# Moving the second-half bias add from the Vector engine to GpSimd, folding 1/127 into the row-maximum mask, and lengthening the pipeline tail by one step

A Trainium2 kernel in raw Bass, reviewed for correctness before it was run.

## The reference

~~~python
import numpy as np
import jax
import jax.numpy as jnp
def _softmax(x, axis=-1):
    return jax.nn.softmax(x, axis=axis)
def _gelu(x):
    return jax.nn.gelu(x, approximate=True)
def _silu(x):
    return jax.nn.silu(x)
def _sigmoid(x):
    return jax.nn.sigmoid(x)
def _layernorm(x, axis=-1, eps=1e-05):
    m = jnp.mean(x, axis=axis, keepdims=True)
    v = jnp.var(x, axis=axis, keepdims=True)
    return (x - m) / jnp.sqrt(v + eps)
def _scatter_add(tgt, idx, src, axis=0):
    return tgt.at[idx].add(src)
def _segment_sum(src, seg, n):
    return jax.ops.segment_sum(src, seg, n)
kernel_name = 'mk_adaln_ffn_d1_seqx_r4_39654d'
def setup_inputs(seed: int=0):
    np.random.seed(seed)
    _w = jnp.asarray
    def _rec_inputs():
        import jax
        import jax.numpy as jnp
        _rk = jax.random.key(seed)
        x = -0.000125 + 0.9999 * jax.random.normal(jax.random.fold_in(_rk, 1), (64, 64, 1024), jnp.float32)
        _lenS = 64 - jax.random.randint(jax.random.fold_in(_rk, 7), (64,), 0, max(1, 64 // 4) + 1, jnp.int32)
        _lenS2 = 64 - jax.random.randint(jax.random.fold_in(_rk, 8), (64,), 0, max(1, 64 // 4) + 1, jnp.int32)
        cond_128 = 0.0061147 + 1.02565 * jax.random.normal(jax.random.fold_in(_rk, 11), (64, 128), jnp.float32)
        fside_S_0 = -0.022604 + 0.987366 * jax.random.normal(jax.random.fold_in(_rk, 12), (64,), jnp.float32)
        return (x, cond_128, fside_S_0)
    x, cond_128, fside_S_0 = _rec_inputs()
    def _L0_cond_setup():
        import jax, jax.numpy as jnp
        import numpy as np
        from jax import lax
        N, C_IN, L = (32, 64, 1024)
        C_OUT, K, GROUPS = (64, 9, 4)
        C_DIM, PAD, STRIDE = (128, 4, 1)
        key = jax.random.key(seed)
        k1, k2, k3, k4, k5 = jax.random.split(key, 5)
        x = jax.random.normal(k1, (N, C_IN, L), dtype=jnp.float32)
        c = jax.random.normal(k2, (N, C_DIM), dtype=jnp.float32)
        weight = jax.random.normal(k3, (C_OUT, C_IN // GROUPS, K), dtype=jnp.float32)
        c_weight = jax.random.normal(k4, (C_OUT, C_DIM), dtype=jnp.float32)
        bias = jax.random.normal(k5, (C_OUT,), dtype=jnp.float32)
        return {'x': x, 'c': c, 'weight': weight, 'c_weight': c_weight, 'bias': bias}
    _L0_cond_all = _L0_cond_setup()
    _L0_cond_in = {k: v for k, v in _L0_cond_all.items() if k in ('weight', 'c_weight')}
    del _L0_cond_all
    def _L0_ffn_setup():
        import jax, jax.numpy as jnp
        import numpy as np
        def _fake_quant(x, bits, axis):
            bound = float(2 ** (bits - 1) - 1)
            absmax = jax.lax.stop_gradient(jnp.max(jnp.abs(x), axis=axis, keepdims=True))
            scale = absmax / bound
            scale = jnp.where(scale == 0.0, jnp.ones_like(scale), scale)
            s = x / scale
            clipped = jnp.clip(s, -bound, bound)
            rounded = clipped + jax.lax.stop_gradient(jnp.round(clipped) - clipped)
            return rounded * scale
        key = jax.random.key(seed)
        k1, k2, k3 = jax.random.split(key, 3)
        B, S, D, F = (4, 512, 1024, 1024)
        x = jax.random.normal(k1, (B, S, D), dtype=jnp.float32)
        kernel = jax.random.normal(k2, (D, F), dtype=jnp.float32) / np.sqrt(D)
        bias = jax.random.normal(k3, (F,), dtype=jnp.float32) * 0.01
        return {'x': x, 'kernel': kernel, 'bias': bias}
    _L0_ffn_all = _L0_ffn_setup()
    _L0_ffn_in = {k: v for k, v in _L0_ffn_all.items() if k in ('kernel', 'bias')}
    del _L0_ffn_all
    return {'x': x, 'cond_128': cond_128, 'fside_S_0': fside_S_0, 'L0_cond_weight': _L0_cond_in['weight'], 'L0_cond_c_weight': _L0_cond_in['c_weight'], 'L0_ffn_kernel': _L0_ffn_in['kernel'], 'L0_ffn_bias': _L0_ffn_in['bias']}
def reference(x, cond_128, fside_S_0, L0_cond_weight, L0_cond_c_weight, L0_ffn_kernel, L0_ffn_bias):
    import jax
    import jax.numpy as jnp
    def _L0_cond_ref(x, c, weight, c_weight, bias):
        import jax, jax.numpy as jnp
        import numpy as np
        from jax import lax
        N, C_IN, L = (32, 64, 1024)
        C_OUT, K, GROUPS = (64, 9, 4)
        C_DIM, PAD, STRIDE = (128, 4, 1)
        out = lax.conv_general_dilated(x, weight, window_strides=(STRIDE,), padding=[(PAD, PAD)], dimension_numbers=('NCH', 'OIH', 'NCH'), feature_group_count=GROUPS)
        ctx = jnp.einsum('nd,od->no', c, c_weight)
        out = out + ctx[:, :, None] + bias[None, :, None]
        return out
    def _L0_ffn_ref(x, kernel, bias):
        import jax, jax.numpy as jnp
        import numpy as np
        def _fake_quant(x, bits, axis):
            bound = float(2 ** (bits - 1) - 1)
            absmax = jax.lax.stop_gradient(jnp.max(jnp.abs(x), axis=axis, keepdims=True))
            scale = absmax / bound
            scale = jnp.where(scale == 0.0, jnp.ones_like(scale), scale)
            s = x / scale
            clipped = jnp.clip(s, -bound, bound)
            rounded = clipped + jax.lax.stop_gradient(jnp.round(clipped) - clipped)
            return rounded * scale
        xq = _fake_quant(x, bits=8, axis=-1)
        kq = _fake_quant(kernel, bits=8, axis=0)
        y = jnp.einsum('bsd,df->bsf', xq, kq)
        bq16 = _fake_quant(bias, bits=16, axis=-1)
        y = y + bq16[None, None, :]
        out = _fake_quant(y, bits=8, axis=-1)
        return out
    x = x + _L0_ffn_ref(_L0_cond_ref(x, cond_128, L0_cond_weight, L0_cond_c_weight, fside_S_0), L0_ffn_kernel, L0_ffn_bias)
    return x
_drawn_inputs = setup_inputs
def setup_inputs(seed=0):
    import zlib
    import numpy as np
    out = dict(_drawn_inputs(seed))
    spreads = {}
    factors = {'L0_ffn_bias': 52.705}
    for name, (base, spread) in spreads.items():
        noise = np.random.default_rng([zlib.crc32(name.encode()), seed]).standard_normal(out[name].shape)
        drawn = base * np.exp(spread * noise) if base else spread * noise
        out[name] = jnp.asarray(drawn.astype(out[name].dtype))
    for name, factor in factors.items():
        out[name] = (out[name] * factor).astype(out[name].dtype)
    return out
~~~

## The kernel before

This version passed the check below.

~~~python
from contextlib import ExitStack
import concourse.bass as bass
from concourse import mybir
ALU = mybir.AluOpType
ACT = mybir.ActivationFunctionType
F32 = mybir.dt.float32
F32R = mybir.dt.float32r
BF16 = mybir.dt.bfloat16
I16 = mybir.dt.int16
AX_X = mybir.AxisListType.X
P = 128
N, C, L = 64, 64, 1024
GROUPS, TAPS, C_DIM = 4, 9, 128
CG = C // GROUPS
Q = P // CG
BLOCKS = L // Q
WIN = BLOCKS + 1
PAD = TAPS // 2
NS = P // CG
TILES = N // NS * GROUPS
F = 1024
HALF = 512
NH = HALF // BLOCKS
JH = HALF // P
TINY = 2.0 ** -126
LAG = (2, 4)
TAIL = LAG[1] + 1
XWIN, XSPLIT, LEVELS, YRING, ORING, RSRING = 4, 3, 6, 5, 5, 8
KB = F // P
K_INT = 4
ACT_K = (1, 3)
DVE_K = (0, 2, 4, 5, 6, 7)
WARM = 2
LAST = TILES - 1
def build(nc, xw, xr, wt, cond_t, cw_t, cond_bias, ker, bias, out):
    with ExitStack() as ctx:
        def sb(name, shape, dt):
            return ctx.enter_context(nc.sbuf_tensor(name, shape, dt))
        def ps(name, shape, dt=F32):
            return ctx.enter_context(nc.psum_tensor(name, shape, dt))
        def sem(name):
            return ctx.enter_context(nc.semaphore(name))
        ident = sb("ident", [P, P], F32)
        ident_b = sb("ident_b", [P, P], BF16)
        ones = sb("ones", [P, P], F32)
        mask = sb("mask", [P, NS], F32)
        same = sb("same", [P, CG], F32)
        same_b = sb("same_b", [P, Q, CG], F32)
        warm = sb("warm", [P, 2], F32)
        select = sb("select", [P, N], F32R)
        w_raw = sb("w_raw", [P, 2, Q, GROUPS, CG], F32)
        w_hi = sb("w_hi", [P, 2, GROUPS, Q, CG], F32R)
        w_lo = sb("w_lo", [P, 2, GROUPS, Q, CG], F32R)
        condt = sb("condt", [C_DIM, N], F32)
        cond2 = sb("cond2", [C_DIM, 2, N], F32)
        cwt = sb("cwt", [C_DIM, C], F32)
        cbias = sb("cbias", [1, C], F32)
        ctx_r = sb("ctx_r", [P, C], F32R)
        ctx2 = sb("ctx2", [P, GROUPS, Q, CG], F32R)
        k_raw = sb("k_raw", [P, KB, Q * P], F32)
        k_max = sb("k_max", [P, KB], F32)
        k_scale = sb("k_scale", [P, KB], F32)
        k_inv = sb("k_inv", [P, KB], F32)
        k_int = sb("k_int", [P, K_INT, Q * P], I16)
        k_scale_b = sb("k_scale_b", [P, F], F32)
        kq = sb("kq", [P, Q, F], BF16)
        b_row = sb("b_row", [P, F], F32)
        b_stat = sb("b_stat", [P, 4], F32)
        b_int = sb("b_int", [P, F], I16)
        bq = sb("bq", [P, F], F32)
        xwin = sb("xwin", [P, XWIN, NS * WIN], F32)
        x_hi = sb("x_hi", [P, XSPLIT, NS, WIN], F32R)
        x_lo = sb("x_lo", [P, XSPLIT, NS, WIN], F32R)
        col_max = sb("col_max", [P, 2, NS, Q], F32)
        scale8 = sb("scale8", [P, 2, NS], F32)
        inv8 = sb("inv8", [P, 2, NS], F32)
        picked = sb("picked", [P, 2, NS], F32)
        row_scale = sb("row_scale", [P, RSRING], F32)
        a_int = sb("a_int", [P, 2, NS * BLOCKS], I16)
        a_t = sb("a_t", [P, LEVELS, Q, NS, CG], BF16)
        y = sb("y", [P, YRING, F], F32)
        y_max = sb("y_max", [P, 2], F32)
        y_scale = sb("y_scale", [P, 2], F32)
        y_inv = sb("y_inv", [P, 2], F32)
        y_int = sb("y_int", [P, 2, F], I16)
        o_sb = sb("o_sb", [P, ORING, F], F32)
        conv_ps = ps("conv_ps", [P, 2, 2, HALF])
        dense_ps = ps("dense_ps", [P, 2, HALF])
        small_ps = ps("small_ps", [P, HALF])
        spread_ps = small_ps[:, 0:NS * Q]
        cmax_ps = small_ps[:, NS * Q:NS * Q + NS]
        rmax_ps = small_ps[:, NS * Q + NS:NS * Q + 2 * NS]
        turn_ps = ps("turn_ps", [P, NS, P], I16)
        s = {name: sem(name) for name in (
            "cond_in", "b_in", "ones_made", "ident_made", "ident_b_made", "warm_made",
            "mask_made", "same_made", "same_b_made", "select_made", "cond_made", "ctx_mm",
            "ctx_rounded", "ctx_made", "w_hi_made", "w_lo_made",
            "k_max_made", "k_scale_made", "k_inv_made", "k_rounded_dve", "k_rounded_act",
            "k_turned", "k_taken", "b_max_made", "b_scale_made", "b_inv_made",
            "b_rounded", "b_made",
            "hi_made", "lo_made", "conv_made", "col_max_made", "col_max_masked",
            "max_spread", "row_max_made", "scale_made", "picked_made", "inv_made", "a_rounded", "a_rounded_dve", "a_turned",
            "a_made", "dense_made0", "dense_made1", "scaled0", "scaled1", "biased0", "biased1",
            "y_max_made", "y_scale_made", "y_inv_made", "y_rounded", "y_dequantised", "o_made", "last_rounded", "last_made")}
        w_in = [sem(f"w_in{i}") for i in range(2)]
        xwin_in = [sem(f"xwin_in{i}") for i in range(XWIN)]
        k_in = [sem(f"k_in{i}") for i in range(KB // 2)]
        x_in = [sem(f"x_in{i}") for i in range(ORING)]
        stored = [sem(f"stored{i}") for i in range(ORING)]
        def conv_cols(at):
            return conv_ps[:, at].rearrange("p h (n b) -> p (h n) b", b=BLOCKS)
        block = ctx.enter_context(nc.Block())
        def wait(eng, name, value):
            if value > 0:
                eng.wait_ge(s[name] if isinstance(name, str) else name, value)
        def there(t):
            return 0 <= t < TILES
        def half(h):
            return slice(h * HALF, (h + 1) * HALF)
        def nth(t, ring):
            return 16 * (t // ring + 1)
        def k_bank(user):
            return dense_ps[:, user % 2 if user < 5 else 1, :]
        K_USERS = (0, 1, 2, 3, "scale0", 4, 5, 6, 7, "scale1")
        def k_taken_of(what):
            return K_USERS.index(what) + 1 if what in K_USERS else 0
        @block.sync
        def _(sp):
            def load_k(pair):
                sp.dma_start(k_raw[:, 2 * pair:2 * pair + 2, :],
                             ker[2 * pair:2 * pair + 2].rearrange("f p d -> p f d")
                             ).then_inc(k_in[pair], 16)
            def load_xwin(t):
                wait(sp, "lo_made", t - XWIN + 1)
                sp.dma_start(xwin[:, t % XWIN, :], xw[t]).then_inc(xwin_in[t % XWIN], 16)
            for ch in range(2):
                sp.dma_start(w_raw[:, ch].rearrange("p q g o -> p (q g o)"), wt[ch]
                             ).then_inc(w_in[ch], 16)
            load_xwin(0)
            load_k(0)
            load_k(1)
            load_xwin(1)
            load_k(2)
            load_k(3)
            load_xwin(2)
            sp.dma_start(b_row[:], bias.partition_broadcast(P)).then_inc(s["b_in"], 16)
            load_xwin(3)
            def load_x(t):
                at = t % ORING
                if t >= ORING:
                    sp.wait_ge(stored[at], nth(t - ORING, ORING))
                sp.dma_start(o_sb[:, at, :], xr[t]).then_inc(x_in[at], 16)
            def store(t):
                sp.wait_ge(s["o_made"], t + 1)
                sp.dma_start(out[t], o_sb[:, t % ORING, :]).then_inc(stored[t % ORING], 16)
            def store_last():
                for h in range(2):
                    sp.wait_ge(s["last_made"], h + 1)
                    sp.dma_start(out[LAST][:, half(h)], o_sb[:, LAST % ORING, half(h)]
                                 ).then_inc(stored[LAST % ORING], 16)
            for k in range(1, TILES + TAIL + 1):
                if XWIN <= k + XWIN - 1 < TILES:
                    load_xwin(k + XWIN - 1)
                if there(k - TAIL + 2):
                    load_x(k - TAIL + 2)
                if 0 <= k - TAIL - 1 < LAST:
                    store(k - TAIL - 1)
            store_last()
            for at in range(ORING):
                sp.wait_ge(stored[at], nth(LAST - (LAST - at) % ORING, ORING)
                           + 16 * (at == LAST % ORING))
        @block.gpsimd
        def _(pool):
            pool.memset(ones[:], 1.0).then_inc(s["ones_made"], 1)
            pool.wait_ge(s["ones_made"], 1)
            pool.affine_select(out=ident[:], in_=ones[:], compare_op=ALU.is_equal, fill=0.0,
                               base=0, pattern=[[-1, P]], channel_multiplier=1
                               ).then_inc(s["ident_made"], 1)
            def split_w(ch):
                pool.wait_ge(s["w_hi_made"], ch + 1)
                pool.tensor_tensor(w_lo[:, ch], w_raw[:, ch].rearrange("p q g o -> p g q o"),
                                   w_hi[:, ch].bitcast(F32), ALU.subtract
                                   ).then_inc(s["w_lo_made"], 1)
            def split(t):
                wait(pool, "hi_made", t + 1)
                wait(pool, "conv_made", t - XSPLIT + 1)
                at = t % XSPLIT
                pool.tensor_tensor(x_lo[:, at].rearrange("p n b -> p (n b)"),
                                   xwin[:, t % XWIN, :],
                                   x_hi[:, at].bitcast(F32).rearrange("p n b -> p (n b)"),
                                   ALU.subtract).then_inc(s["lo_made"], 1)
            def add_x(t):
                at = t % ORING
                wait(pool, "y_dequantised", t + 1)
                pool.wait_ge(x_in[at], nth(t, ORING))
                pool.tensor_tensor(o_sb[:, at, :], y[:, t % YRING, :], o_sb[:, at, :], ALU.add
                                   ).then_inc(s["o_made"], 1)
            for ch in range(2):
                split_w(ch)
            for t in range(2):
                split(t)
            for k in range(TILES + TAIL):
                if there(k + 2):
                    split(k + 2)
                if 0 <= k - TAIL < LAST:
                    add_x(k - TAIL)
        @block.scalar
        def _(act):
            act.dma_start(condt[:], cond_t).then_inc(s["cond_in"], 16)
            act.dma_start(cwt[:], cw_t).then_inc(s["cond_in"], 16)
            act.dma_start(cbias[:], cond_bias.unsqueeze(0)).then_inc(s["cond_in"], 16)
            act.wait_ge(s["ones_made"], 1)
            act.activation(warm[:], ones[:, 0:2], ACT.Copy, scale=ones[:, 2:3]
                           ).then_inc(s["warm_made"], 1)
            act.wait_ge(s["ident_made"], 1)
            act.copy(ident_b[:], ident[:]).then_inc(s["ident_b_made"], 1)
            for part in range(2):
                rows = slice(part * N, (part + 1) * N)
                act.copy(select[rows, :], ident[rows, rows]).then_inc(s["select_made"], 1)
            act.wait_ge(s["cond_in"], 48)
            act.copy(cond2[:], condt[:].unsqueeze(1).to_broadcast([C_DIM, 2, N])
                     ).then_inc(s["cond_made"], 1)
            for ch in range(2):
                act.wait_ge(w_in[ch], 16)
                act.copy(w_hi[:, ch], w_raw[:, ch].rearrange("p q g o -> p g q o")
                         ).then_inc(s["w_hi_made"], 1)
            def round_x(t):
                wait(act, xwin_in[t % XWIN], nth(t, XWIN))
                wait(act, "conv_made", t - XSPLIT + 1)
                wait(act, "lo_made", t - XSPLIT + 1)
                act.copy(x_hi[:, t % XSPLIT].rearrange("p n b -> p (n b)"),
                         xwin[:, t % XWIN, :]).then_inc(s["hi_made"], 1)
            def k_round(fb):
                act.wait_ge(s["k_inv_made"], fb // 2 + 1)
                act.activation(k_int[:, fb % K_INT], k_raw[:, fb, :], ACT.Copy,
                               scale=k_inv[:, fb:fb + 1]).then_inc(s["k_rounded_act"], 1)
            def k_take(user):
                act.wait_ge(s["k_turned"], user + 1)
                what = K_USERS[user]
                if what in ("scale0", "scale1"):
                    ins = act.copy(k_scale_b[:, half(int(what[-1]))], k_bank(user))
                else:
                    ins = act.copy(kq[:, :, what * P:(what + 1) * P],
                                   k_bank(user).bitcast(I16).rearrange("b (q f) -> b q f", q=Q))
                ins.then_inc(s["k_taken"], 1)
            def bias_levels():
                act.wait_ge(s["b_inv_made"], 1)
                act.activation(b_int[:], b_row[:], ACT.Copy, scale=b_stat[:, 2:3]
                               ).then_inc(s["b_rounded"], 1)
                act.wait_ge(s["b_rounded"], 1)
                act.activation(bq[:], b_int[:], ACT.Copy, scale=b_stat[:, 1:2]
                               ).then_inc(s["b_made"], 1)
            def take_levels(t):
                wait(act, "a_turned", t + 1)
                wait(act, "dense_made0", t - LEVELS + 1)
                wait(act, "dense_made1", t - LEVELS + 1)
                act.copy(a_t[:, t % LEVELS].rearrange("b q j o -> b j q o"),
                         turn_ps[:].rearrange("b j (q o) -> b j q o", q=Q)
                         ).then_inc(s["a_made"], 1)
            def round_levels(t):
                at = t % 2
                wait(act, "inv_made", t + 1)
                wait(act, "a_turned", t - 1)
                for n in range(NS // 2, NS):
                    ins = act.activation(a_int[:, at, n * BLOCKS:(n + 1) * BLOCKS],
                                         conv_cols(at)[:, n, :], ACT.Copy,
                                         scale=inv8[:, at, n:n + 1])
                ins.then_inc(s["a_rounded"], 1)
            def quantise(t):
                wait(act, "y_inv_made", t + 1)
                wait(act, "y_dequantised", t - 1)
                act.activation(y_int[:, t % 2], y[:, t % YRING, :], ACT.Copy,
                               scale=y_inv[:, t % 2:t % 2 + 1]).then_inc(s["y_rounded"], 1)
                wait(act, "y_rounded", t + 1)
                act.activation(y[:, t % YRING, :], y_int[:, t % 2], ACT.Copy,
                               scale=y_scale[:, t % 2:t % 2 + 1]).then_inc(s["y_dequantised"], 1)
            def quantise_last():
                at = LAST % 2
                wait(act, "y_inv_made", LAST + 1)
                wait(act, "y_dequantised", LAST - 1)
                for h in range(2):
                    act.activation(y_int[:, at, half(h)], y[:, LAST % YRING, half(h)], ACT.Copy,
                                   scale=y_inv[:, at:at + 1]).then_inc(s["last_rounded"], 1)
            round_x(0)
            k_round(1)
            k_take(0)
            k_take(1)
            round_x(1)
            for k in range(TILES + TAIL - 1):
                if k == 2:
                    take_levels(1)
                    k_take(5)
                    k_take(6)
                    round_x(4)
                    bias_levels()
                elif k == 3:
                    k_take(7)
                    k_take(8)
                    take_levels(2)
                    round_x(5)
                else:
                    if k == 4:
                        k_take(9)
                    if there(k - 1):
                        take_levels(k - 1)
                    if there(k + 2):
                        round_x(k + 2)
                if k == 0:
                    k_round(3)
                    k_take(2)
                    k_take(3)
                    k_take(4)
                if there(k - TAIL):
                    quantise(k - TAIL)
                if there(k):
                    round_levels(k)
            quantise_last()
        @block.tensor
        def _(pe):
            def warm_up():
                for i in range(WARM):
                    pe.matmul(dense_ps[:, 1, :].rearrange("p (i f) -> p i f", f=P), ident[:],
                              ident[:].unsqueeze(1).to_broadcast([P, JH, P]),
                              start=True, stop=True)
            pe.wait_ge(s["ident_made"], 1)
            warm_up()
            pe.wait_ge(s["cond_made"], 1)
            pe.matmul(small_ps[:, 0:C], cond2[:].rearrange("d p n -> d (p n)"), cwt[:],
                      start=True, stop=False)
            pe.matmul(small_ps[:, 0:C], ones[0:1, :], cbias[:], start=False, stop=True
                      ).then_inc(s["ctx_mm"], 1)
            warm_up()
            def conv(t):
                at, g, n0 = t % 2, t % GROUPS, t // GROUPS * NS
                x_at = t % XSPLIT
                wait(pe, "a_rounded_dve", t - 1)
                wait(pe, "a_rounded", t - 1)
                wait(pe, "hi_made", t + 1)
                for hs in range(2):
                    ns = slice(n0 + hs * NH, n0 + (hs + 1) * NH)
                    mm = pe.matmul(
                        conv_ps[:, at, hs, :].rearrange("p (n b) -> p n b", n=NH),
                        ctx2[:, g].rearrange("k q o -> k (q o)"),
                        select[:, ns].unsqueeze(2).to_broadcast([P, NH, BLOCKS]),
                        start=True, stop=False, skip_group_check=True)
                for x, w in ((x_hi, w_hi), (x_hi, w_lo), (x_lo, w_hi)):
                    if x is x_lo:
                        wait(pe, "lo_made", t + 1)
                    for ch in range(2):
                        for hs in range(2):
                            mm = pe.matmul(
                                conv_ps[:, at, hs, :].rearrange("p (n b) -> p n b", n=NH),
                                w[:, ch, g].rearrange("p q o -> p (q o)"),
                                x[:, x_at, hs * NH:(hs + 1) * NH, ch:ch + BLOCKS],
                                start=False, stop=False, skip_group_check=True)
                mm.then_inc(s["conv_made"], 1)
            def spread_max(t):
                wait(pe, "col_max_masked", t + 1)
                if t == 0:
                    pe.wait_ge(s["same_b_made"], 1)
                pe.matmul(spread_ps, same_b[:].rearrange("p q o -> p (q o)"),
                          col_max[:, t % 2].rearrange("p n q -> p (n q)"),
                          start=True, stop=True).then_inc(s["max_spread"], 1)
            def turn_levels(t):
                wait(pe, "a_rounded_dve", t + 1)
                wait(pe, "a_rounded", t + 1)
                wait(pe, "a_made", t)
                for j in range(NS):
                    mm = pe.transpose(turn_ps[:, j, :].bitcast(BF16),
                                      a_int[:, t % 2, j * BLOCKS:(j + 1) * BLOCKS].bitcast(BF16),
                                      ident_b[:])
                mm.then_inc(s["a_turned"], 1)
            def dense(t, h):
                wait(pe, "a_made", t + 1)
                wait(pe, f"biased{h}", t)
                if t == 0:
                    pe.wait_ge(s["k_taken"], k_taken_of(f"scale{h}"))
                for q in range(Q):
                    mm = pe.matmul(dense_ps[:, h, :],
                                   a_t[:, t % LEVELS, q].rearrange("b j o -> b (j o)"),
                                   kq[:, q, half(h)], start=(q == 0), stop=(q == Q - 1))
                mm.then_inc(s[f"dense_made{h}"], 1)
            def k_turn(user):
                wait(pe, "k_taken", user if user > 5 else user - 1)
                what = K_USERS[user]
                if what in ("scale0", "scale1"):
                    h = int(what[-1])
                    pe.wait_ge(s["k_inv_made"], 2 * (h + 1))
                    for j in range(JH):
                        f = h * JH + j
                        mm = pe.matmul(k_bank(user)[:, j * P:(j + 1) * P],
                                       k_scale[:, f:f + 1].to_broadcast([P, P]), ident[:],
                                       start=True, stop=True)
                else:
                    if what in ACT_K:
                        pe.wait_ge(s["k_rounded_act"], ACT_K.index(what) + 1)
                    else:
                        pe.wait_ge(s["k_rounded_dve"], DVE_K.index(what) + 1)
                    for q in range(Q):
                        mm = pe.transpose(
                            k_bank(user).bitcast(BF16)[:, q * P:(q + 1) * P],
                            k_int[:, what % K_INT, q * P:(q + 1) * P].bitcast(BF16), ident_b[:])
                mm.then_inc(s["k_turned"], 1)
            pe.wait_ge(s["ident_b_made"], 1)
            pe.wait_ge(s["w_lo_made"], 2)
            pe.wait_ge(s["select_made"], 2)
            pe.wait_ge(s["ctx_made"], 2)
            def k_turns(first, last):
                for user in range(first, last + 1):
                    k_turn(user)
            for k in range(TILES + LAG[1]):
                if k == 4:
                    k_turn(9)
                if there(k):
                    conv(k)
                if k == 0:
                    k_turns(0, 1)
                if k == 1:
                    k_turns(2, 4)
                if k == 3:
                    k_turns(7, 8)
                if k in (2, 3, TILES):
                    dense(k - LAG[0], 0)
                    if k == TILES:
                        dense(k - LAG[1], 1)
                    turn_levels(k - 1)
                    if k == 2:
                        k_turns(5, 6)
                    if there(k):
                        spread_max(k)
                elif k == 1:
                    spread_max(k)
                    turn_levels(k - 1)
                else:
                    if there(k - 1):
                        turn_levels(k - 1)
                    if there(k - LAG[0]):
                        dense(k - LAG[0], 0)
                    if there(k):
                        spread_max(k)
                    if there(k - LAG[1]):
                        dense(k - LAG[1], 1)
        @block.vector
        def _(dve):
            dve.wait_ge(s["ident_made"], 1)
            dve.tensor_reduce(mask[:], ident[:].rearrange("p (q o) -> p q o", q=Q), AX_X, ALU.add
                              ).then_inc(s["mask_made"], 1)
            dve.tensor_reduce(same[:], ident[:].rearrange("p (q o) -> p o q", q=Q), AX_X, ALU.add
                              ).then_inc(s["same_made"], 1)
            dve.wait_ge(s["same_made"], 1)
            dve.tensor_copy(same_b[:], same[:].unsqueeze(1).to_broadcast([P, Q, CG])
                            ).then_inc(s["same_b_made"], 1)
            dve.wait_ge(s["ctx_mm"], 1)
            dve.tensor_copy(ctx_r[:], small_ps[:, 0:C]).then_inc(s["ctx_rounded"], 1)
            dve.wait_ge(s["ctx_rounded"], 1)
            dve.tensor_copy(ctx2[0:N], ctx_r[0:N].bitcast(F32).rearrange("k (g o) -> k g o", g=GROUPS)
                            .unsqueeze(2).to_broadcast([N, GROUPS, Q, CG])
                            ).then_inc(s["ctx_made"], 1)
            dve.tensor_tensor(
                ctx2[N:P],
                small_ps[N:P, 0:C].rearrange("k (g o) -> k g o", g=GROUPS)
                .unsqueeze(2).to_broadcast([N, GROUPS, Q, CG]),
                ctx_r[N:P].bitcast(F32).rearrange("k (g o) -> k g o", g=GROUPS)
                .unsqueeze(2).to_broadcast([N, GROUPS, Q, CG]), ALU.subtract
                ).then_inc(s["ctx_made"], 1)
            def k_levels(pair):
                fs = slice(2 * pair, 2 * pair + 2)
                dve.wait_ge(k_in[pair], 16)
                dve.tensor_reduce(k_max[:, fs], k_raw[:, fs, :], AX_X, ALU.max,
                                  apply_absolute_value=True).then_inc(s["k_max_made"], 1)
                dve.wait_ge(s["k_max_made"], pair + 1)
                dve.tensor_scalar(k_scale[:, fs], k_max[:, fs], 1.0 / 127, TINY, ALU.mult,
                                  ALU.max).then_inc(s["k_scale_made"], 1)
                dve.wait_ge(s["k_scale_made"], pair + 1)
                dve.reciprocal(k_inv[:, fs], k_scale[:, fs]).then_inc(s["k_inv_made"], 1)
                dve.wait_ge(s["k_inv_made"], pair + 1)
                for fb in (2 * pair, 2 * pair + 1):
                    if fb in DVE_K:
                        wait(dve, "k_taken", k_taken_of(fb - K_INT))
                        dve.tensor_scalar(k_int[:, fb % K_INT], k_raw[:, fb, :],
                                          k_inv[:, fb:fb + 1], None, ALU.mult
                                          ).then_inc(s["k_rounded_dve"], 1)
            def bias_scale():
                dve.wait_ge(s["b_in"], 16)
                dve.tensor_reduce(b_stat[:, 0:1], b_row[:], AX_X, ALU.max,
                                  apply_absolute_value=True).then_inc(s["b_max_made"], 1)
                dve.wait_ge(s["b_max_made"], 1)
                dve.tensor_scalar(b_stat[:, 1:2], b_stat[:, 0:1], 1.0 / 32767, TINY, ALU.mult,
                                  ALU.max).then_inc(s["b_scale_made"], 1)
                dve.wait_ge(s["b_scale_made"], 1)
                dve.reciprocal(b_stat[:, 2:3], b_stat[:, 1:2]).then_inc(s["b_inv_made"], 1)
            def scale_half(t, h):
                wait(dve, f"dense_made{h}", t + 1)
                dve.scalar_tensor_tensor(out=dense_ps[:, h, :], in0=dense_ps[:, h, :],
                                         scalar=row_scale[:, t % RSRING:t % RSRING + 1],
                                         in1=k_scale_b[:, half(h)],
                                         op0=ALU.mult, op1=ALU.mult).then_inc(s[f"scaled{h}"], 1)
            def add_bias(t, h):
                wait(dve, f"scaled{h}", t + 1)
                wait(dve, "b_made", 1)
                wait(dve, "o_made", t - YRING + 1)
                dve.tensor_tensor(y[:, t % YRING, half(h)], dense_ps[:, h, :], bq[:, half(h)],
                                  ALU.add).then_inc(s[f"biased{h}"], 1)
            def column_max(t):
                wait(dve, "conv_made", t + 1)
                dve.tensor_reduce(cmax_ps,
                                  conv_ps[:, t % 2].rearrange("p h (n b) -> p (h n) b", b=BLOCKS),
                                  AX_X, ALU.max, apply_absolute_value=True
                                  ).then_inc(s["col_max_made"], 1)
                wait(dve, "col_max_made", t + 1)
                wait(dve, "max_spread", t - 1)
                if t == 0:
                    dve.wait_ge(s["mask_made"], 1)
                dve.tensor_tensor(col_max[:, t % 2], cmax_ps.unsqueeze(2).to_broadcast([P, NS, Q]),
                                  mask[:].unsqueeze(1).to_broadcast([P, NS, Q]), ALU.mult
                                  ).then_inc(s["col_max_masked"], 1)
            def levels(t):
                at, r_at = t % 2, t % RSRING
                wait(dve, "max_spread", t + 1)
                dve.tensor_reduce(rmax_ps, spread_ps.rearrange("p (n q) -> p n q", q=Q),
                                  AX_X, ALU.max).then_inc(s["row_max_made"], 1)
                wait(dve, "row_max_made", t + 1)
                dve.tensor_scalar(scale8[:, at], rmax_ps, 1.0 / 127, TINY, ALU.mult,
                                  ALU.max).then_inc(s["scale_made"], 1)
                wait(dve, "scaled1", t - RSRING + 1)
                dve.tensor_tensor_reduce(out=picked[:, at], in0=rmax_ps, in1=mask[:],
                                         scale=1.0 / 127, scalar=0.0, op0=ALU.mult, op1=ALU.add,
                                         accum_out=row_scale[:, r_at:r_at + 1]
                                         ).then_inc(s["picked_made"], 1)
                wait(dve, "scale_made", t + 1)
                dve.reciprocal(inv8[:, at], scale8[:, at]).then_inc(s["inv_made"], 1)
                wait(dve, "inv_made", t + 1)
                wait(dve, "a_turned", t - 1)
                half_n = NS // 2
                dve.tensor_tensor(a_int[:, at, 0:HALF].rearrange("p (n b) -> p n b", b=BLOCKS),
                                  conv_cols(at)[:, 0:half_n, :],
                                  inv8[:, at, 0:half_n].unsqueeze(2)
                                  .to_broadcast([P, half_n, BLOCKS]), ALU.mult
                                  ).then_inc(s["a_rounded_dve"], 1)
            def out_scale(t):
                at = slice(t % 2, t % 2 + 1)
                wait(dve, "biased0", t + 1)
                wait(dve, "biased1", t + 1)
                dve.tensor_reduce(y_max[:, at], y[:, t % YRING, :], AX_X, ALU.max,
                                  apply_absolute_value=True).then_inc(s["y_max_made"], 1)
                wait(dve, "y_max_made", t + 1)
                wait(dve, "y_dequantised", t - 1)
                dve.tensor_scalar(y_scale[:, at], y_max[:, at], 1.0 / 127, TINY, ALU.mult,
                                  ALU.max).then_inc(s["y_scale_made"], 1)
                wait(dve, "y_scale_made", t + 1)
                dve.reciprocal(y_inv[:, at], y_scale[:, at]).then_inc(s["y_inv_made"], 1)
            def add_x_last():
                at, o_at = LAST % 2, LAST % ORING
                dve.wait_ge(x_in[o_at], nth(LAST, ORING))
                for h in range(2):
                    dve.wait_ge(s["last_rounded"], h + 1)
                    dve.scalar_tensor_tensor(out=o_sb[:, o_at, half(h)], in0=y_int[:, at, half(h)],
                                             scalar=y_scale[:, at:at + 1],
                                             in1=o_sb[:, o_at, half(h)],
                                             op0=ALU.mult, op1=ALU.add
                                             ).then_inc(s["last_made"], 1)
            k_levels(0)
            for k in range(TILES + TAIL):
                if there(k):
                    column_max(k)
                if k < 3:
                    k_levels(1 + k)
                if there(k - TAIL):
                    out_scale(k - TAIL)
                if there(k - LAG[0]):
                    scale_half(k - LAG[0], 0)
                if there(k):
                    levels(k)
                if k == 1:
                    bias_scale()
                if there(k - LAG[0]):
                    add_bias(k - LAG[0], 0)
                if there(k - LAG[1]):
                    scale_half(k - LAG[1], 1)
                    add_bias(k - LAG[1], 1)
            add_x_last()
def kernel(x, cond_128, fside_S_0, L0_cond_weight, L0_cond_c_weight, L0_ffn_kernel, L0_ffn_bias):
    import numpy as np
    import concourse.bacc as bacc
    from concourse.bass_utils import run_bass_kernel_spmd
    x = np.asarray(x).reshape(N // NS, NS, GROUPS, CG, L)
    padded = np.pad(x, ((0, 0),) * 4 + ((PAD, PAD),))
    windows = padded.reshape(N // NS, NS, GROUPS, CG, WIN, Q)[..., ::-1].transpose(0, 2, 5, 3, 1, 4)
    taps = np.asarray(L0_cond_weight).reshape(GROUPS, CG, CG, TAPS)[..., ::-1].transpose(2, 3, 0, 1)
    taps = np.pad(taps.reshape(CG, TAPS, C), ((0, 0), (Q - 1, Q - 1), (0, 0)))
    toeplitz = np.stack([np.stack([taps[:, Q * (1 - ch) + u:Q * (1 - ch) + u + Q]
                                   for u in range(Q)]) for ch in range(2)])
    turned = np.asarray(L0_ffn_kernel).reshape(P, Q, KB, P).transpose(2, 3, 1, 0)
    arrays = {
        "x_windows": windows.reshape(TILES, P, NS * WIN),
        "x_rows": x.transpose(0, 2, 1, 3, 4).reshape(TILES, P, L),
        "taps": toeplitz.reshape(2, P, Q * C),
        "cond_t": np.asarray(cond_128).T,
        "c_weight_t": np.asarray(L0_cond_c_weight).T,
        "cond_bias": np.asarray(fside_S_0),
        "ffn_kernel": turned.reshape(KB, P, Q * P),
        "ffn_bias": np.asarray(L0_ffn_bias),
    }
    arrays = {k: np.ascontiguousarray(v) for k, v in arrays.items()}
    nc = bacc.Bacc("TRN2", target_bir_lowering=False, num_devices=1)
    args = [nc.dram_tensor(k, v.shape, mybir.dt.from_np(v.dtype), kind="ExternalInput").ap()
            for k, v in arrays.items()]
    out = nc.dram_tensor("out", (TILES, P, F), F32, kind="ExternalOutput").ap()
    build(nc, *args, out)
    got = run_bass_kernel_spmd(nc, [arrays], core_ids=[0]).results[0]["out"]
    return np.ascontiguousarray(got.reshape(N // NS, GROUPS, NS, CG, F).transpose(0, 2, 1, 3, 4)
                                ).reshape(N, C, F)
~~~

## The change

The change takes work off the Vector engine. The scaled second half of each dense product goes from PSUM straight into `y`, so TensorE can refill the bank after `scaled1`, and GpSimd adds the bias in place for every tile but the last. Multiplying the column maximum by `mask_q` (the mask over 127), after a floor of `127 * TINY`, makes the spread row maximum already the int8 scale, which drops `scale8` and one instruction per tile. `TAIL` grows by one so that GpSimd has a pipeline step in which to add the bias.

~~~diff
--- before.py
+++ after.py
@@ -23,9 +23,9 @@
 NH = HALF // BLOCKS
 JH = HALF // P
 TINY = 2.0 ** -126
 LAG = (2, 4)
-TAIL = LAG[1] + 1
+TAIL = LAG[1] + 2
 XWIN, XSPLIT, LEVELS, YRING, ORING, RSRING = 4, 3, 6, 5, 5, 8
 KB = F // P
 K_INT = 4
 ACT_K = (1, 3)
@@ -43,8 +43,9 @@
         ident = sb("ident", [P, P], F32)
         ident_b = sb("ident_b", [P, P], BF16)
         ones = sb("ones", [P, P], F32)
         mask = sb("mask", [P, NS], F32)
+        mask_q = sb("mask_q", [P, NS], F32)
         same = sb("same", [P, CG], F32)
         same_b = sb("same_b", [P, Q, CG], F32)
         warm = sb("warm", [P, 2], F32)
         select = sb("select", [P, N], F32R)
@@ -71,9 +72,8 @@
         xwin = sb("xwin", [P, XWIN, NS * WIN], F32)
         x_hi = sb("x_hi", [P, XSPLIT, NS, WIN], F32R)
         x_lo = sb("x_lo", [P, XSPLIT, NS, WIN], F32R)
         col_max = sb("col_max", [P, 2, NS, Q], F32)
-        scale8 = sb("scale8", [P, 2, NS], F32)
         inv8 = sb("inv8", [P, 2, NS], F32)
         picked = sb("picked", [P, 2, NS], F32)
         row_scale = sb("row_scale", [P, RSRING], F32)
         a_int = sb("a_int", [P, 2, NS * BLOCKS], I16)
@@ -92,15 +92,15 @@
         rmax_ps = small_ps[:, NS * Q + NS:NS * Q + 2 * NS]
         turn_ps = ps("turn_ps", [P, NS, P], I16)
         s = {name: sem(name) for name in (
             "cond_in", "b_in", "ones_made", "ident_made", "ident_b_made", "warm_made",
-            "mask_made", "same_made", "same_b_made", "select_made", "cond_made", "ctx_mm",
+            "mask_made", "mask_q_made", "same_made", "same_b_made", "select_made", "cond_made", "ctx_mm",
             "ctx_rounded", "ctx_made", "w_hi_made", "w_lo_made",
             "k_max_made", "k_scale_made", "k_inv_made", "k_rounded_dve", "k_rounded_act",
             "k_turned", "k_taken", "b_max_made", "b_scale_made", "b_inv_made",
             "b_rounded", "b_made",
             "hi_made", "lo_made", "conv_made", "col_max_made", "col_max_masked",
-            "max_spread", "row_max_made", "scale_made", "picked_made", "inv_made", "a_rounded", "a_rounded_dve", "a_turned",
+            "max_spread", "row_max_made", "picked_made", "inv_made", "a_rounded", "a_rounded_dve", "a_turned",
             "a_made", "dense_made0", "dense_made1", "scaled0", "scaled1", "biased0", "biased1",
             "y_max_made", "y_scale_made", "y_inv_made", "y_rounded", "y_dequantised", "o_made", "last_rounded", "last_made")}
         w_in = [sem(f"w_in{i}") for i in range(2)]
         xwin_in = [sem(f"xwin_in{i}") for i in range(XWIN)]
@@ -116,8 +116,10 @@
         def there(t):
             return 0 <= t < TILES
         def half(h):
             return slice(h * HALF, (h + 1) * HALF)
+        def pool_adds(t, h):
+            return h == 1 and t < LAST
         def nth(t, ring):
             return 16 * (t // ring + 1)
         def k_bank(user):
             return dense_ps[:, user % 2 if user < 5 else 1, :]
@@ -188,8 +190,13 @@
                 pool.tensor_tensor(x_lo[:, at].rearrange("p n b -> p (n b)"),
                                    xwin[:, t % XWIN, :],
                                    x_hi[:, at].bitcast(F32).rearrange("p n b -> p (n b)"),
                                    ALU.subtract).then_inc(s["lo_made"], 1)
+            def add_bias(t, h):
+                wait(pool, f"scaled{h}", t + 1)
+                wait(pool, "b_made", 1)
+                pool.tensor_tensor(y[:, t % YRING, half(h)], y[:, t % YRING, half(h)],
+                                   bq[:, half(h)], ALU.add).then_inc(s[f"biased{h}"], 1)
             def add_x(t):
                 at = t % ORING
                 wait(pool, "y_dequantised", t + 1)
                 pool.wait_ge(x_in[at], nth(t, ORING))
@@ -199,8 +206,10 @@
                 split_w(ch)
             for t in range(2):
                 split(t)
             for k in range(TILES + TAIL):
+                if there(k - LAG[1] - 1) and pool_adds(k - LAG[1] - 1, 1):
+                    add_bias(k - LAG[1] - 1, 1)
                 if there(k + 2):
                     split(k + 2)
                 if 0 <= k - TAIL < LAST:
                     add_x(k - TAIL)
@@ -371,9 +380,9 @@
                                       ident_b[:])
                 mm.then_inc(s["a_turned"], 1)
             def dense(t, h):
                 wait(pe, "a_made", t + 1)
-                wait(pe, f"biased{h}", t)
+                wait(pe, f"scaled{h}" if pool_adds(t - 1, h) else f"biased{h}", t)
                 if t == 0:
                     pe.wait_ge(s["k_taken"], k_taken_of(f"scale{h}"))
                 for q in range(Q):
                     mm = pe.matmul(dense_ps[:, h, :],
@@ -446,8 +455,11 @@
             dve.tensor_reduce(mask[:], ident[:].rearrange("p (q o) -> p q o", q=Q), AX_X, ALU.add
                               ).then_inc(s["mask_made"], 1)
             dve.tensor_reduce(same[:], ident[:].rearrange("p (q o) -> p o q", q=Q), AX_X, ALU.add
                               ).then_inc(s["same_made"], 1)
+            dve.wait_ge(s["mask_made"], 1)
+            dve.tensor_scalar(mask_q[:], mask[:], 1.0 / 127, None, ALU.mult
+                              ).then_inc(s["mask_q_made"], 1)
             dve.wait_ge(s["same_made"], 1)
             dve.tensor_copy(same_b[:], same[:].unsqueeze(1).to_broadcast([P, Q, CG])
                             ).then_inc(s["same_b_made"], 1)
             dve.wait_ge(s["ctx_mm"], 1)
@@ -490,9 +502,14 @@
                 dve.wait_ge(s["b_scale_made"], 1)
                 dve.reciprocal(b_stat[:, 2:3], b_stat[:, 1:2]).then_inc(s["b_inv_made"], 1)
             def scale_half(t, h):
                 wait(dve, f"dense_made{h}", t + 1)
-                dve.scalar_tensor_tensor(out=dense_ps[:, h, :], in0=dense_ps[:, h, :],
+                if pool_adds(t, h):
+                    wait(dve, "o_made", t - YRING + 1)
+                    to = y[:, t % YRING, half(h)]
+                else:
+                    to = dense_ps[:, h, :]
+                dve.scalar_tensor_tensor(out=to, in0=dense_ps[:, h, :],
                                          scalar=row_scale[:, t % RSRING:t % RSRING + 1],
                                          in1=k_scale_b[:, half(h)],
                                          op0=ALU.mult, op1=ALU.mult).then_inc(s[f"scaled{h}"], 1)
             def add_bias(t, h):
@@ -509,27 +526,27 @@
                                   ).then_inc(s["col_max_made"], 1)
                 wait(dve, "col_max_made", t + 1)
                 wait(dve, "max_spread", t - 1)
                 if t == 0:
-                    dve.wait_ge(s["mask_made"], 1)
-                dve.tensor_tensor(col_max[:, t % 2], cmax_ps.unsqueeze(2).to_broadcast([P, NS, Q]),
-                                  mask[:].unsqueeze(1).to_broadcast([P, NS, Q]), ALU.mult
-                                  ).then_inc(s["col_max_masked"], 1)
+                    dve.wait_ge(s["mask_q_made"], 1)
+                dve.scalar_tensor_tensor(out=col_max[:, t % 2],
+                                         in0=cmax_ps.unsqueeze(2).to_broadcast([P, NS, Q]),
+                                         scalar=127 * TINY,
+                                         in1=mask_q[:].unsqueeze(1).to_broadcast([P, NS, Q]),
+                                         op0=ALU.max, op1=ALU.mult
+                                         ).then_inc(s["col_max_masked"], 1)
             def levels(t):
                 at, r_at = t % 2, t % RSRING
                 wait(dve, "max_spread", t + 1)
                 dve.tensor_reduce(rmax_ps, spread_ps.rearrange("p (n q) -> p n q", q=Q),
                                   AX_X, ALU.max).then_inc(s["row_max_made"], 1)
                 wait(dve, "row_max_made", t + 1)
-                dve.tensor_scalar(scale8[:, at], rmax_ps, 1.0 / 127, TINY, ALU.mult,
-                                  ALU.max).then_inc(s["scale_made"], 1)
+                dve.reciprocal(inv8[:, at], rmax_ps).then_inc(s["inv_made"], 1)
                 wait(dve, "scaled1", t - RSRING + 1)
                 dve.tensor_tensor_reduce(out=picked[:, at], in0=rmax_ps, in1=mask[:],
-                                         scale=1.0 / 127, scalar=0.0, op0=ALU.mult, op1=ALU.add,
+                                         scale=1.0, scalar=0.0, op0=ALU.mult, op1=ALU.add,
                                          accum_out=row_scale[:, r_at:r_at + 1]
                                          ).then_inc(s["picked_made"], 1)
-                wait(dve, "scale_made", t + 1)
-                dve.reciprocal(inv8[:, at], scale8[:, at]).then_inc(s["inv_made"], 1)
                 wait(dve, "inv_made", t + 1)
                 wait(dve, "a_turned", t - 1)
                 half_n = NS // 2
                 dve.tensor_tensor(a_int[:, at, 0:HALF].rearrange("p (n b) -> p n b", b=BLOCKS),
@@ -576,9 +593,10 @@
                 if there(k - LAG[0]):
                     add_bias(k - LAG[0], 0)
                 if there(k - LAG[1]):
                     scale_half(k - LAG[1], 1)
-                    add_bias(k - LAG[1], 1)
+                    if not pool_adds(k - LAG[1], 1):
+                        add_bias(k - LAG[1], 1)
             add_x_last()
 def kernel(x, cond_128, fside_S_0, L0_cond_weight, L0_cond_c_weight, L0_ffn_kernel, L0_ffn_bias):
     import numpy as np
     import concourse.bacc as bacc
~~~

## The check

The check is the build for the chip, then a run in the instruction-level simulator with its race detector on. The run must end, and the outputs must be finite and agree with the reference within bounds. The ways it can end:

A. it passes
B. a data race: two accesses to the same memory (SBUF, PSUM or DRAM) that nothing orders, a PSUM bank conflict among them
C. a semaphore race: a wait that different increments can meet, or an increment or clear that is not ordered with a wait and can change what the wait sees
D. deadlock or hang: instructions wait on each other for ever, whether the build finds the cycle, the simulator stops, or the run times out
E. NaN or inf turns up in an output or on the way
F. wrong values: finite, but they differ from the reference by more than the check allows
G. a read of memory that was never written or still holds another tile's data, or an access out of bounds
H. the build refuses the kernel: no space, an operand or instruction that the hardware rules do not allow, or a check of the builder such as low-precision accumulation
I. the chip stops the program with an error

## The review, before the run

Constants: `TILES` = 32, `LAST` = 31, `LAG` = (2, 4), `TAIL` = 6, `YRING` = `ORING` = 5.

**Loop ranges.**
- GpSimd runs k = 0..37, with `add_bias(k-5, 1)` for tiles 0..30 and `add_x(k-6)` for tiles 0..30.
- The Vector engine runs k = 0..37, so `out_scale` covers 0..31.
- ScalarE runs k = 0..36, so `quantise` covers 0..30, followed by `quantise_last`.
- Sync issues `load_x(t)` at k = t+4. The `store(t-5)` it waits for was issued at k = t+2.
- All counts close.

**Ring `y`.** `scale_half(t,1)` now writes `y`, guarded by `wait(dve, "o_made", t - YRING + 1)`, which is `add_x(t-5)`. The first-half write of tile t, at k = t+2, needs `add_x(t-5)` from GpSimd's step t+1. That is tight but not circular. GpSimd's in-place add follows `scaled1 >= t+1`, and `bq` is covered by `b_made`.

**Bank `dense_ps[1]`.** For every t ≤ 31, `pool_adds(t-1, 1)` holds, so `dense(t,1)` waits `scaled1 >= t`. The Vector engine has then finished reading the bank. The last tile still scales in place.

**Bank `small_ps`.** `spread_max(t+1)` needs `col_max_masked` of t+1, which follows both `rmax_ps` reads of tile t in Vector order. No PE write meets a Vector access.

**`inv8`.** `reciprocal` now precedes `tensor_tensor_reduce`, and both consumers still wait `inv_made`. Reuse after two tiles is ordered through `a_rounded` and `a_rounded_dve`, `conv(t)` and `max_spread`. `row_scale` still precedes `a_rounded_dve` in Vector order.

**Numerics.** Each spread sum has one nonzero term, `max(cmax, 127*TINY) * (1/127)`. `rmax_ps` is therefore the scale, its reciprocal is finite, and the `scale=1.0` pick matches the old value. `mask_q` is waited for through `mask_q_made`.

**Operands.** `column_max` has only one PSUM tensor input, GpSimd touches only SBUF, and space hardly changes. The chain GpSimd k → Vector k-1 → conv k-1 → split at GpSimd k-3 always steps backwards, so it makes no deadlock.

**Semaphore `biased1`, the place that deserves the least trust.** It now has two producers. GpSimd increments it for tiles 0..30, which is 31 increments. The Vector engine increments it for tile 31 through `if not pool_adds(k - LAG[1], 1): add_bias(k - LAG[1], 1)`. The consumer is `out_scale`, with `wait(dve, "biased1", t + 1)`.

- At Vector k = 35, `out_scale(29)` waits `biased1 >= 30`. That proves GpSimd finished tiles 0..29.
- Still at k = 35, `scale_half(31,1)` and `add_bias(31,1)` run, and the Vector engine increments `biased1`.
- At k = 36, `out_scale(30)` waits `biased1 >= 31`. Thirty GpSimd increments plus the Vector engine's own make 31, whether or not GpSimd has added the bias to tile 30.

Nothing before the Vector increment waits for GpSimd's tile 30:
- `add_bias(31,1)` waits `scaled1 >= 32`, a Vector count.
- It waits `o_made >= 27`, which is `add_x(26)` at GpSimd k = 32. GpSimd's tile-30 bias add is at k = 35.
- `dense(31,1)` now waits `scaled1 >= 31` instead of `biased1`, so that path gives no order either.

The window is real. Before its tile-30 bias add, GpSimd must finish `add_x(28)`, a 1024-column two-input add. The Trainium skill's GPSIMD Engine Reference puts two-input elementwise at about half the Vector engine's speed, so this takes roughly 2 µs, plus about 1 µs for the bias add. Meanwhile the Vector engine runs one reduction and two 512-column operations, so the two increments fall close together in either order.

If the wait passes early, `out_scale(30)` reduces `y[:, 0, :]` while GpSimd may be rewriting its second half. The unordered access to `y` is a consequence of the ambiguous wait. The kernel elsewhere keeps one semaphore per producing engine, such as `a_rounded` and `a_rounded_dve`; `biased1` breaks that pattern.

Chances: A 6, B 24, C 62, D 2, E 1, F 2, G 1, H 2, I 0.

Forecast: C

## The result

The version failed with a semaphore race.

~~~text
SemaphoreRace: DVE (I-3915) waits for semaphore $147 biased1 >= 31, which can be met by Pool (I-530) (incremented it to 31) and also by DVE (I-3912) (incremented it to 32): on hardware the wait may pass after either.
~~~

## The repair

A later version passed the same check. Against the failing version:

~~~diff
--- before.py
+++ after.py
@@ -100,7 +100,7 @@
             "b_rounded", "b_made",
             "hi_made", "lo_made", "conv_made", "col_max_made", "col_max_masked",
             "max_spread", "row_max_made", "picked_made", "inv_made", "a_rounded", "a_rounded_dve", "a_turned",
-            "a_made", "dense_made0", "dense_made1", "scaled0", "scaled1", "biased0", "biased1",
+            "a_made", "dense_made0", "dense_made1", "scaled0", "scaled1", "biased0", "biased1", "biased_last",
             "y_max_made", "y_scale_made", "y_inv_made", "y_rounded", "y_dequantised", "o_made", "last_rounded", "last_made")}
         w_in = [sem(f"w_in{i}") for i in range(2)]
         xwin_in = [sem(f"xwin_in{i}") for i in range(XWIN)]
@@ -381,7 +381,7 @@
                 mm.then_inc(s["a_turned"], 1)
             def dense(t, h):
                 wait(pe, "a_made", t + 1)
-                wait(pe, f"scaled{h}" if pool_adds(t - 1, h) else f"biased{h}", t)
+                wait(pe, "scaled1" if h else "biased0", t)
                 if t == 0:
                     pe.wait_ge(s["k_taken"], k_taken_of(f"scale{h}"))
                 for q in range(Q):
@@ -517,7 +517,7 @@
                 wait(dve, "b_made", 1)
                 wait(dve, "o_made", t - YRING + 1)
                 dve.tensor_tensor(y[:, t % YRING, half(h)], dense_ps[:, h, :], bq[:, half(h)],
-                                  ALU.add).then_inc(s[f"biased{h}"], 1)
+                                  ALU.add).then_inc(s["biased_last" if h else "biased0"], 1)
             def column_max(t):
                 wait(dve, "conv_made", t + 1)
                 dve.tensor_reduce(cmax_ps,
@@ -557,7 +557,10 @@
             def out_scale(t):
                 at = slice(t % 2, t % 2 + 1)
                 wait(dve, "biased0", t + 1)
-                wait(dve, "biased1", t + 1)
+                if pool_adds(t, 1):
+                    wait(dve, "biased1", t + 1)
+                else:
+                    wait(dve, "biased_last", 1)
                 dve.tensor_reduce(y_max[:, at], y[:, t % YRING, :], AX_X, ALU.max,
                                   apply_absolute_value=True).then_inc(s["y_max_made"], 1)
                 wait(dve, "y_max_made", t + 1)
~~~

## Which parts matter

Each of these was run through the same check:

- only the part of the repair at lines 103 to 103 (from `"a_made", "dense_made0", "dense_made1", "scaled0", "scaled1", "biased0`) of the failing version: failed with a semaphore race, as before
- only the part of the repair at lines 384 to 384 (from `wait(pe, f"scaled{h}" if pool_adds(t - 1, h) else f"biased{h}", t)`) of the failing version: failed with a semaphore race, as before
- the repair without its part at lines 384 to 384 (from `wait(pe, f"scaled{h}" if pool_adds(t - 1, h) else f"biased{h}", t)`) of the failing version: passed the check
- the repair without its part at lines 520 to 520 (from `ALU.add).then_inc(s[f"biased{h}"], 1)`) of the failing version: failed with a semaphore race, as before
- the repair without its part at lines 560 to 560 (from `wait(dve, "biased1", t + 1)`) of the failing version: deadlocked ("DeadlockException: Deadlock detected! / simulate(): machine quiescent with 6 timeline(s) still parked — deadlock: /   core 0 I-1164: parked on SemWait { wait: SyncWait { sync_type: semaphore, id: 151, ant_name: Some("y_inv_made"), wait_mode: sem_ge_imm, wait_value: Some(32), wait_reg: None }, receive_overhead_ns: 4 }")

## Why

**The cause.** The change gives the semaphore `biased1` two incrementing engines. In GpSimd's new `add_bias`, `.then_inc(s[f"biased{h}"], 1)` runs with h = 1 for tiles 0 to 30, because `pool_adds` is `h == 1 and t < LAST`. The Vector engine keeps the last tile through `if not pool_adds(k - LAG[1], 1):`, and its `add_bias` ends in the same `then_inc(s[f"biased{h}"], 1)`. That is 31 increments from one engine and one from the other, all read by `wait(dve, "biased1", t + 1)` in `out_scale`.

**The order of events.** In the Vector engine's program, trip k = 35 runs `out_scale(29)`, then `scale_half(31, 1)` and `add_bias(31, 1)`. Trip k = 36 begins with `out_scale(30)`, which waits for `biased1 >= 31`. The Vector increment for tile 31 therefore stands before the wait for tile 30.

The wait `biased1 >= 30` in `out_scale(29)` proves only that GpSimd has finished tiles 0 to 29. The sum can then reach 31 by GpSimd's add for tile 30 or by the Vector engine's add for tile 31. Nothing orders GpSimd's tile 30 before the Vector increment: that increment needs `scaled1` at 32 and `o_made` at 27, the latter being `add_x(26)`.

The message names this pair. In the simulated run the Pool instruction brought the semaphore to 31 and the DVE instruction brought it to 32, so the order happened to be the wanted one; the checker objects that the wait does not require it.

The other waits are not ambiguous. Those up to 30 come before the Vector increment in the same engine's program, and the wait for 32 needs every increment.

**What the repair does.** Three parts work together:
- The name `biased_last` in the semaphore list.
- `s["biased_last" if h else "biased0"]` on the Vector engine's add.
- The branch in `out_scale` that waits for `biased_last` on the last tile and for `biased1` otherwise.

After this, `biased1` is incremented by GpSimd alone, so `biased1 >= 31` means that tile 30 has its bias. This is a cure: the wait now proves the fact that the reduction over `y` relies on.

The runs of parts agree:
- The declaration alone still races.
- Without the part at line 520 the Vector engine still increments `biased1`, and the race remains.
- Without the part at line 560 the run deadlocks. GpSimd's increments stop at 31, and `out_scale(31)` on the Vector engine waits for `biased1 >= 32` before its `reciprocal` into `y_inv`. `quantise_last` on ScalarE waits for `y_inv_made >= 32`, which only that `reciprocal` can supply; this is the parked wait in the printed message. That the Vector engine is parked at `biased1` follows from the counts, since only one of the six parked timelines is printed.

The repair without the declaration was not run; the dictionary `s` would then lack the key.

The part at line 384 is unrelated. For h = 1 the old expression already chose `scaled1` for every tile, because t - 1 is at most 30, and for h = 0 it chose `biased0`. The repair without that part passed.

The evidence does not settle how often the wrong increment would arrive first.

## On a chip

It can, if the Vector engine's increment lets the wait pass while GpSimd's bias add for tile 30 is unfinished: `out_scale(30)` may then reduce `y` before or during that add, which can give tile 30 a wrong `y_max` and scale, and ScalarE could quantise or overwrite the same slot too early. This rests on the code and on the tool's words "on hardware the wait may pass after either"; the reported run had the right order, and no chip run is shown.

## The review in hindsight

The forecast was right, and the wait, the two increments and the count matched the tool's message. The deciding step was to list who increments `biased1` for which tiles and then place the odd increment in Vector order: "Thirty GpSimd increments plus the Vector engine's own make 31, whether or not GpSimd has added the bias to tile 30." The review then closed the other routes to an order, `scaled1`, `o_made` and `dense(31,1)`, before calling the wait ambiguous. It also separated the ambiguous wait from the `y` access that follows from it, which is why it chose C over B.

One claim is weaker than it sounds. "so the two increments fall close together in either order" rests on rough durations and leaves out other waits, such as `add_x(28)` waiting for `y_dequantised`. The report shows the Pool increment first, and the verdict needed only the missing order, not the closeness.

## What to carry to other kernels

When part of an engine's work moves to another engine and a special case stays behind, list every instruction that increments each shared semaphore. If two engines increment one counter, ask of every wait whether a different mix of increments can reach its value; here the count became ambiguous in the trips next to the special case. Give each producing engine its own semaphore and change the consumer's wait together with the increment: here, changing the increment without the wait led to a deadlock.
